# A change to a kernel

A Trainium2 kernel in raw Bass. Each change is traced through the code before it is run; then its result is given, and at the end why.

## The inputs

From the reference program:

~~~python
kernel_name = 'mk_audio_tower_d1_tok_audfeat1024_r4_3d0579'
~~~

The reference program's inputs, by name, type and shape:

~~~text
x: float32 [32, 128, 375]
L0_tok_W: float32 [256, 128]
L0_tok_b: float32 [256]
L0_attn_wq: float32 [256, 256]
L0_attn_bq: float32 [256]
L0_attn_wk: float32 [128, 256]
L0_attn_bk: float32 [128]
L0_attn_wv: float32 [128, 256]
L0_attn_bv: float32 [128]
L0_attn_wo: float32 [256, 256]
L0_attn_bo: float32 [256]
L0_attn_ln_g: float32 [256]
L0_attn_ln_b: float32 [256]
L0_ffn_w_gate: float32 [1024, 256]
L0_ffn_w_up: float32 [1024, 256]
L0_ffn_w_down: float32 [256, 1024]
~~~

## The kernel

This version passes the check below. Parts that the changes do not touch are left out, as marked.

~~~python
import concourse.bass as bass
from concourse import mybir
from contextlib import ExitStack
FP32 = mybir.dt.float32
BF16 = mybir.dt.bfloat16
ALU = mybir.AluOpType
ACT = mybir.ActivationFunctionType
AX = mybir.AxisListType
B, C, T = 32, 128, 375
E = 256
H, HK, D = 16, 8, 16
KV = HK * D
INNER = 1024
P = 125
TILES = T // P
HALVES = E // 128
QUADS = H // 4
STEPS = QUADS * TILES
PARTS = 3
Q_BLOCKS = (0, 0, 0, 1, 1, 2)
K_BLOCKS = (0, 1, 2, 0, 1, 0)
BLOCKS = len(Q_BLOCKS)
Q_RUNS = ((0, 0, 3), (3, 1, 2), (5, 2, 1))
K_RUNS = ((0, 3), (3, 2), (5, 1))
STACK_DMAS = 2
ROWS = BLOCKS * D
SHIFT_ROWS = ROWS + PARTS
HH = H // 2
NJ = INNER // 128
CHUNK = 512
ALPHA = 0.1
LN_EPS = 1e-5
MIN_AMAX = 1e-5
MAX_FACTOR = 127.0 / MIN_AMAX
MAGIC = 12582912.0
VEC = {"tok_b": (0, 256), "ln_g": (256, 512), "ln_b": (512, 768), "bo": (768, 1024), "bv": (1024, 1152)}
WQ, WK, WV, WO, WG, WU, WD = range(7)
SCORES, MAXIMA, PROJECT, EMBED, OUTPUT = 0, 1, 2, 3, -1
USES = [
# ... lines 40 to 59 left out
NAME_AT = {slot: name for slot, name, _ in USES}
STAGE_OF = {name: stage for _, name, stage in USES}
def live(it, stage):
    return not isinstance(it, int) or 0 <= it + stage < B
def clear_semaphores(nc, semaphores):
    with nc.Block() as block:
        @block.sync
        def _(sp):
            for s in semaphores:
                sp.sem_clear(s)
def wait_alone(engine, semaphore, value, passed):
    engine.wait_ge(semaphore, value)
    engine.sem_inc(passed, 1)
def run_iterations(engine, iteration):
    for it in range(-EMBED, 1):
        iteration(it, it % 2)
    with engine.Fori(0, (B - EMBED - 1) // 2) as pair:
        for e in range(2):
            iteration(pair * 2 + (1 + e), (1 + e) % 2)
    for it in range(B - EMBED, B + 1):
        iteration(it, it % 2)
def prepare_weights(nc, ins, w, gu_scratch, down_scratch, sem):
    qkv_t, wo_t, gu_t, down_t, tokw_t, vectors, qk_bias = ins
    with ExitStack() as ctx:
        sb = lambda n, s, d: ctx.enter_context(nc.sbuf_tensor(n, s, d))
        total_ps = ctx.enter_context(nc.psum_tensor("total_ps", [128, CHUNK], FP32))
# ... lines 86 to 136 left out
        def _(pool):
            nc.gpsimd.memset(ones[:, :], 1.0).then_inc(ones_set, 1)
            nc.gpsimd.memset(w.ident[:, :], 0.0).then_inc(ident_zero, 1)
            nc.gpsimd.memset(w.ident16[:, :], 0.0).then_inc(ident_zero, 1)
            nc.gpsimd.memset(w.decay[:, :], 1.0 - ALPHA)
            nc.gpsimd.memset(w.unit_step[:, :], 1.0 / 127.0)
            nc.gpsimd.memset(w.power[:, :], -0.5).then_inc(constants_set, 1)
            pool.wait_ge(ident_zero, 2)
            for m in (w.ident, w.ident16):
                nc.gpsimd.affine_select(out=m[:, :], in_=m[:, :], compare_op=ALU.not_equal, fill=1.0, base=0,
                                        pattern=[[-1, 128]], channel_multiplier=1).then_inc(constants_set, 1)
            pool.wait_ge(constants_set, 3)
        @block.tensor
        def _(pe):
            pe.wait_ge(ones_set, 1)
            pe.wait_ge(sums_ready, 7)
            nc.tensor.matmul(total_ps[:, 0:7], ones[:, :], sums[:, :], start=True, stop=True).then_inc(total_ready, 1)
# ... lines 154 to 168 left out
        def _(dve):
            seen = set()
            for i, src, _, _, load in pieces:
                if load not in seen:
                    seen.add(load)
                    dve.wait_ge(loaded[load], 16)
                if i not in (WU, WD):
                    nc.vector.tensor_reduce(sums[:, i:i + 1], src, axis=AX.XY, op=ALU.add,
                                            apply_absolute_value=True).then_inc(sums_ready, 1)
            dve.wait_ge(halves_ready, 4)
            nc.vector.tensor_tensor(sums[:, WU:WD + 1], half_sums[:, 0:4:2], half_sums[:, 1:4:2], ALU.add)\
                .then_inc(sums_ready, 2)
            dve.wait_ge(total_ready, 1)
# ... lines 182 to 186 left out
            nc.vector.reciprocal(inverse[:, :], w.scale[:, :]).then_inc(vector_step, 1)
            nc.vector.tensor_scalar(w.step[:, :], w.scale[:, :], 1.0 / 127.0, None, ALU.mult)
            dve.wait_ge(vector_step, 2)
            for i in (WG, WU, WD):
                nc.vector.tensor_scalar(src_of[i], src_of[i], inverse[:, i:i + 1], 1.0, ALU.mult, ALU.min)\
                    .then_inc(big_clipped, 1)
                dve.wait_ge(big_clipped, i - WG + 1)
                nc.vector.tensor_scalar(src_of[i], src_of[i], -1.0, MAGIC, ALU.max, ALU.add).then_inc(big_step, 1)
            small = (WQ, WK, WV, WO)
            for i in small:
# ... lines 197 to 199 left out
            for i in small:
                last = nc.vector.tensor_scalar(src_of[i], src_of[i], -1.0, MAGIC, ALU.max, ALU.add)
            last.then_inc(vector_step, 1)
            dve.wait_ge(vector_step, 4)
            for i in small:
                last = nc.vector.tensor_scalar(dst_of[i], src_of[i], -MAGIC, None, ALU.add)
            last.then_inc(vector_step, 1)
            dve.wait_ge(vector_step, 5)
def attention_stage(nc, x, w, resid, resid_sum, k_scratch, q_scratch, shift_scratch, sem):
    with ExitStack() as ctx:
        sb = lambda n, s, d: ctx.enter_context(nc.sbuf_tensor(n, s, d))
        vec = lambda n: w.vec[:, VEC[n][0]:VEC[n][1]]
        scores_ps = ctx.enter_context(nc.psum_tensor("scores_ps", [128, 2, 2, CHUNK], FP32))
        maxima_ps = ctx.enter_context(nc.psum_tensor("maxima_ps", [128, 2, CHUNK], FP32))
        heads_ps = ctx.enter_context(nc.psum_tensor("heads_ps", [128, CHUNK], FP32))
        work_ps = ctx.enter_context(nc.psum_tensor("work_ps", [128, CHUNK], FP32))
# ... lines 216 to 259 left out
        passed = sem("passed")
# ... lines 261 to 294 left out
        H_STEPS, A_STEPS, SPLIT_STEPS, SHIFT_STEPS = 2, 4, 4, 5
        SAVE_COUNT = 16 * len(Q_RUNS)
        tile_cols = lambda t: slice(P * t, P * (t + 1))
        def resid_tiles(b):
            return resid[:, bass.ds(b * TILES, TILES), :]
        def resid_tile(b, t, n=1):
            return resid[:, bass.ds(b * TILES + t, n), :]
        @block.sync
        def _(sp):
            def store_shift(half, b):
                wait_alone(sp, emptied[f"shift{half}"], b + 1, passed)
                if not isinstance(b, int) or b > 0:
                    wait_alone(sp, shift_loaded[half], b * 16, passed)
                sp.dma_start(shift_scratch[half], shift_t[half][:, :]).then_inc(shift_saved[half], 16)
            def load_shift(half, b, parity):
                wait_alone(sp, shift_saved[half], b * 16 + 16, passed)
                sp.dma_start(q_stack[parity][ROWS:SHIFT_ROWS, HH * half:HH * (half + 1), :],
                             shift_scratch[half].rearrange("(p h) n -> p h n", p=PARTS)).then_inc(shift_loaded[half], 16)
            def save_keys(b, parity):
                wait_alone(sp, split_step[0], b * SPLIT_STEPS + SPLIT_STEPS, passed)
                if not isinstance(b, int) or b > 1:
                    for half in range(2):
                        wait_alone(sp, stack_loaded[half], (b - 1) * (STACK_DMAS * 16), passed)
                for at, n in K_RUNS:
                    sp.dma_start(k_scratch[parity, at:at + n].rearrange("r d h n -> (d h) r n"), parts[:, 0, 0:n, :])\
                        .then_inc(parts_saved[0], 16)
            def save_queries(half, b, parity):
                wait_alone(sp, split_step[1 + half], b * SPLIT_STEPS + SPLIT_STEPS, passed)
                if not isinstance(b, int) or b > 1:
                    wait_alone(sp, stack_loaded[half], (b - 1) * (STACK_DMAS * 16), passed)
                for at, part, repeats in Q_RUNS:
                    sp.dma_start(q_scratch[parity, half, at:at + repeats].rearrange("r c n -> c r n"),
                                 parts[:, 1 + half, part, :].unsqueeze(1).broadcast_to((128, repeats, T)))\
                        .then_inc(parts_saved[1 + half], 16)
            def load_stack(half, b, parity):
                wait_alone(sp, parts_saved[0], (b + 1) * SAVE_COUNT, passed)
                wait_alone(sp, parts_saved[1 + half], (b + 1) * SAVE_COUNT, passed)
                heads, pairs = slice(HH * half, HH * (half + 1)), slice(HK // 2 * half, HK // 2 * (half + 1))
                sp.dma_start(q_stack[parity][0:ROWS, heads, :].rearrange("r h n -> r (h n)"),
                             q_scratch[parity, half].rearrange("r (d h) n -> (r d) (h n)", d=D)).then_inc(stack_loaded[half], 16)
                sp.dma_start(k_stack[parity][0:ROWS, pairs, :].rearrange("r h n -> r (h n)"),
                             k_scratch[parity, :, :, pairs, :].rearrange("r d h n -> (r d) (h n)")).then_inc(stack_loaded[half], 16)
# ... lines 337 to 364 left out
            def work_bank_free(name, it):
                order = [u[1] for u in USES]
                at = order.index(name)
                for back in range(1, len(order) + 1):
                    earlier = order[(at - back) % len(order)]
                    b = it - (1 if back > at else 0)
                    if live(b, STAGE_OF[earlier]):
                        pe.wait_ge(emptied[earlier], b + STAGE_OF[earlier] + 1)
                        return
            def turn(dst, src, ident):
                return nc.tensor.transpose(dst, src, ident)
# ... lines 376 to 423 left out
            def slot(i, it):
                if i in NAME_AT and live(it, STAGE_OF[NAME_AT[i]]):
                    work(NAME_AT[i], it)
# ... lines 427 to 495 left out
        def _(act):
            def exps(n, k, s):
                act.wait_ge(scores_ready[n], s * 2 + (k + 1))
                nc.scalar.activation(probs[:, n % TILES, 2 * k:2 * k + 2, :], scores_ps[0:P, k, :, 0:T], ACT.Exp,
                                     scale=float(D) ** -0.5).then_inc(probs_ready[n], 1)
            def copy_heads(q, b):
                act.wait_ge(heads_done[q], b + 1)
                if q == 0 and (not isinstance(b, int) or b > 0):
                    act.wait_ge(filled["back2"], b)
                nc.scalar.activation(heads_sb[:, q, :], heads_ps[:, 0:T], ACT.Copy).then_inc(heads_copied[q], 1)
            def empty(name, it):
                b = it + STAGE_OF[name]
                later = not isinstance(b, int) or b > 0
                act.wait_ge(filled[name], b + 1)
                if name in ("x0", "x1"):
# ... lines 511 to 513 left out
                elif name.startswith("qkv"):
                    t = int(name[3])
                    if t == 0:
                        if later:
                            act.wait_ge(v_scaled, b)
                    ins = nc.scalar.activation(qkv_tokens[:, t, :], work_ps[0:P, :], ACT.Copy, scale=token_scale[:, 0, t:t + 1])
                elif name in ("kT", "q0T", "q1T"):
                    i = ("kT", "q0T", "q1T").index(name)
                    if later:
                        act.wait_ge(split_step[i], b * SPLIT_STEPS)
                    ins = nc.scalar.activation(channels[:, i, :], work_ps[:, 0:T], ACT.Identity,
                                               bias=w.qk_bias[:, i:i + 1], scale=w.scale[:, (WK, WQ, WQ)[i]:(WK, WQ, WQ)[i] + 1])
                else:
                    half = int(name[5])
                    if later:
                        act.wait_ge(shift_saved[half], b * 16)
                    ins = nc.scalar.activation(
# ... lines 531 to 533 left out
            def centre(tiles, src, dst, negmean, done):
                for t in tiles:
                    nc.scalar.activation(dst(t), src(t), ACT.Identity, bias=negmean[:, t:t + 1]).then_inc(done, 1)
            def squares(tiles, src, out, junk, done):
                for t in tiles:
                    nc.scalar.activation(junk[:, t, :], src[:, t, :], ACT.Square, accum_out=out[:, t:t + 1])\
                        .then_inc(done, 1)
            def centre_heads(t, o):
                act.wait_ge(a_stat, o * TILES + t + 1)
                centre([t], lambda t: attn[:, t, :], lambda t: attn[:, t, :], a_negmean, a_centred_ready)
            def square_heads(t, o):
                act.wait_ge(a_centred_ready, o * TILES + t + 1)
                squares([t], attn, a_squares, square_junk[0], a_squares_ready)
            def centre_tokens(t, d):
                if t == 0:
                    wait_alone(act, h_stat, d + 1, passed)
                    if not isinstance(d, int) or d > 0:
                        wait_alone(act, filled["x1"], d, passed)
                centre([t], lambda t: resid_tile(d, t).rearrange("p a e -> p (a e)"),
                       lambda t: h_centred[:, t, :], h_negmean, h_centred_ready)
            def square_tokens(t, d):
                act.wait_ge(h_centred_ready, d * TILES + t + 1)
                squares([t], h_centred, h_squares, square_junk[1], h_squares_ready)
            def square_affine(t, o):
                if t == 0:
                    act.wait_ge(a_affine, o + 1)
                squares([t], attn, u_squares, square_junk[0], u_squares_ready)
# ... lines 561 to 573 left out
            def do_extras(n, k, it):
                for work, which, stage in extras.get((n, k), ()):
                    if live(it, stage):
                        work(which, it + stage)
            def slot(i, it):
                name = NAME_AT.get(i)
                if name and not name.startswith(("tok", "back", "wo")) and live(it, STAGE_OF[name]):
                    empty(name, it)
            def iteration(it, parity):
                for n in range(STEPS):
                    slot(2 * n, it)
                    if live(it, SCORES):
                        exps(n, 0, it + SCORES)
                    do_extras(n, 0, it)
                    slot(2 * n + 1, it)
                    if live(it, SCORES):
                        exps(n, 1, it + SCORES)
                    do_extras(n, 1, it)
            run_iterations(act, iteration)
        @block.vector
        def _(dve):
# ... lines 595 to 597 left out
            def maximum(n, u, m):
                q, t = divmod(n, TILES)
                if n % (STEPS // 2) == 0 and u == 0 and (not isinstance(m, int) or m > 0):
                    dve.wait_ge(shift_step[n // (STEPS // 2)], m * SHIFT_STEPS)
                dve.wait_ge(max_ready[n // 2], m * 8 + (4 * (n % 2) + u + 1))
                head = 4 * q + u
                nc.vector.tensor_reduce(maxima[:, t, head:head + 1], maxima_ps[0:P, u % 2, 0:T], axis=AX.X, op=ALU.max)\
                    .then_inc(max_taken[n // 2], 1)
            def scan(direction, d):
                decay = w.decay[:, :].broadcast_to((C, T))
                if direction == 0:
                    dve.wait_ge(x_loaded, d * 16 + 16)
                    nc.vector.tensor_scalar(x_ends[:, :], x_sb[:, 0:T:T - 1], 1.0 / ALPHA, None, ALU.mult)\
                        .then_inc(ends_ready, 1)
                    if not isinstance(d, int) or d > 0:
# ... lines 613 to 615 left out
                    nc.vector.tensor_tensor_scan(average[:, :], decay, x_sb[:, :], initial=x_ends[:, 0:1],
                                                 op0=ALU.mult, op1=ALU.add).then_inc(scanned, 1)
                else:
                    nc.vector.tensor_tensor_scan(backward[:, :][:, ::-1], decay, x_sb[:, :][:, ::-1],
                                                 initial=x_ends[:, 1:2], op0=ALU.mult, op1=ALU.add).then_inc(scanned, 1)
            def embed(name, d):
                if name == "tok01" and (not isinstance(d, int) or d > 0):
                    dve.wait_ge(h_centred_ready, d * TILES)
                dve.wait_ge(filled[name], d + 1)
                for i, t in enumerate((0, 1) if name == "tok01" else (2,)):
                    last = nc.vector.scalar_tensor_tensor(
                        out=resid_tile(d, t).rearrange("p a e -> p (a e)"), in0=work_ps[0:P, E * i:E * (i + 1)],
                        scalar=ALPHA / 2, in1=vec("tok_b"), op0=ALU.mult, op1=ALU.add, accum_out=h_sum[:, t:t + 1])
                last.then_inc(emptied[name], 1)
                if name == "tok2":
                    dve.wait_ge(emptied[name], d + 1)
                    nc.vector.tensor_scalar(h_negmean[:, :], h_sum[:, :], -1.0 / E, None, ALU.mult).then_inc(h_stat, 1)
            def take_heads(t, o):
                name = f"back{t}"
# ... lines 635 to 644 left out
                dve.wait_ge(emptied[name], o + 1)
                nc.vector.tensor_scalar(a_negmean[:, t:t + 1], a_sum[:, t:t + 1], -1.0 / E, None, ALU.mult)\
                    .then_inc(a_stat, 1)
            def project_out(name, o):
                dve.wait_ge(filled[name], o + 1)
                dve.wait_ge(bias_added, o + 1)
                for i, t in enumerate((0, 1) if name == "wo01" else (2,)):
                    tile = resid_tile(o, t).rearrange("p a e -> p (a e)")
                    last = nc.vector.scalar_tensor_tensor(
                        out=tile, in0=work_ps[0:P, E * i:E * (i + 1)], scalar=out_scale[:, 0, t:t + 1],
                        in1=tile, op0=ALU.mult, op1=ALU.add, accum_out=resid_sum[:, bass.ds(o * TILES + t, 1)])
                last.then_inc(emptied[name], 1)
            def largest(t, src, amax, inverse, done, b):
                nc.vector.tensor_reduce(amax[:, t:t + 1], src[:, t, :], axis=AX.X, op=ALU.max,
                                        apply_absolute_value=True).then_inc(done, 1)
                if t == TILES - 1:
                    dve.wait_ge(done, b * (TILES + 1) + TILES)
                    nc.vector.reciprocal(inverse, amax[:, :]).then_inc(done, 1)
            def scale_factors(small, gain, amax, scales, weight_steps, done, b):
                limit, top, inverse, factor = (small[:, small.shape[1] - 4 + i, :] for i in range(4))
                nc.vector.tensor_scalar(limit, gain, MAX_FACTOR, None, ALU.mult).then_inc(done, 1)
                nc.vector.tensor_tensor(top, gain, amax[:, :], ALU.mult).then_inc(done, 1)
                dve.wait_ge(done, b * 4 + 2)
                nc.vector.scalar_tensor_tensor(out=factor, in0=inverse, scalar=127.0, in1=limit,
                                               op0=ALU.mult, op1=ALU.min).then_inc(done, 1)
                n = weight_steps.shape[1]
                nc.vector.scalar_tensor_tensor(
                    out=scales, in0=top.unsqueeze(1).broadcast_to((P, n, TILES)), scalar=MIN_AMAX,
                    in1=weight_steps.unsqueeze(2).broadcast_to((P, n, TILES)), op0=ALU.max, op1=ALU.mult).then_inc(done, 1)
            def slot(i, it):
                name = NAME_AT.get(i)
                if not name or not live(it, STAGE_OF[name]):
                    return
                b = it + STAGE_OF[name]
                if name.startswith("tok"):
                    embed(name, b)
                elif name.startswith("back"):
                    take_heads(int(name[4]), b)
                elif name.startswith("wo"):
                    project_out(name, b)
            def scale_heads(t, o):
                if t == 0:
                    dve.wait_ge(a_step, o * A_STEPS + 2)
                nc.vector.scalar_tensor_tensor(out=attn[:, t, :], in0=attn[:, t, :], scalar=a_small[:, 1, t:t + 1],
                                               in1=vec("ln_g"), op0=ALU.mult, op1=ALU.mult).then_inc(a_multiplied, 1)
            def largest_head(t, o):
                if t == 0:
                    dve.wait_ge(a_affine, o + 1)
                largest(t, attn, u_amax, a_small[:, 6, :], u_amax_ready, o)
            def largest_token(t, d):
                dve.wait_ge(h_centred_ready, d * TILES + t + 1)
                if t == 0 and (not isinstance(d, int) or d > 0):
                    dve.wait_ge(h_scaled, d * 4)
                largest(t, h_centred, h_amax, h_small[:, 4, :], h_amax_ready, d)
            def head_factors(_, o):
                dve.wait_ge(a_step, o * A_STEPS + A_STEPS)
                scale_factors(a_small, a_small[:, 3, :], u_amax, out_scale[:, :, :], w.step[0:P, WO:WO + 1], a_scaled, o)
            def token_factors(_, d):
                dve.wait_ge(h_step, d * H_STEPS + H_STEPS)
                if not isinstance(d, int) or d > 0:
                    dve.wait_ge(emptied["qkv2"], d)
                scale_factors(h_small, h_small[:, 1, :], h_amax, token_scale[:, :, :], w.unit_step[0:P, :], h_scaled, d)
# ... lines 707 to 711 left out
                (6, 0): [(scale_heads, 1, OUTPUT)],
                (7, 1): [(largest_head, 0, OUTPUT), (largest_head, 1, OUTPUT)],
                (7, 3): [(largest_head, 2, OUTPUT), (largest_token, 1, EMBED)],
                (8, 0): [(largest_token, 0, EMBED)],
                (8, 3): [(head_factors, 0, OUTPUT)],
                (10, 0): [(largest_token, 2, EMBED)],
                (10, 1): [(token_factors, 0, EMBED)],
            }
            def iteration(it, parity):
                for n in range(STEPS):
                    slot(2 * n, it)
                    for u in range(4):
                        if u == 2:
                            slot(2 * n + 1, it)
                        if live(it, MAXIMA):
                            maximum(n, u, it + MAXIMA)
                        for work, which, stage in extras.get((n, u), ()):
                            if live(it, stage):
                                work(which, it + stage)
            run_iterations(dve, iteration)
        @block.gpsimd
        def _(pool):
            ts, tt = nc.gpsimd.tensor_scalar, nc.gpsimd.tensor_tensor
            half_power = w.power[:, :]
            for p in range(2):
                nc.gpsimd.memset(k_stack[p][ROWS:SHIFT_ROWS, :, :], 1.0).then_inc(rows_of_ones, 1)
            pool.wait_ge(rows_of_ones, 2)
            def scale_values(m, parity):
                wait_alone(pool, emptied["qkv2"], m + 1, passed)
                if not isinstance(m, int) or m > 1:
                    wait_alone(pool, heads_done[QUADS - 1], m - 1, passed)
                heads = values[parity][:, :, :, 0:D]
                ts(heads, qkv_tokens[:, :, E + KV:E + 2 * KV].rearrange("p t (h d) -> p t h d", d=D),
                   w.scale[0:P, WV:WV + 1], 0.0, ALU.mult, ALU.add).then_inc(v_scaled, 1)
            def add_value_bias(m, parity):
                heads = values[parity][:, :, :, 0:D]
                wait_alone(pool, v_scaled, m + 1, passed)
                tt(heads, heads,
                   vec("bv").rearrange("p (h d) -> p h d", d=D).unsqueeze(1).broadcast_to((P, TILES, HK, D)),
                   ALU.add).then_inc(v_ready, 1)
            def split_shift(half, b):
                step = lambda k: b * SHIFT_STEPS + k
                done = shift_step[half]
                part = lambda i: shift_parts[:, half, :, i, :]
                wait_alone(pool, max_taken[STEPS // 4 - 1 if half == 0 else STEPS // 2 - 1], b * 8 + 8, passed)
                if not isinstance(b, int) or b > 0:
                    wait_alone(pool, filled[f"shift{half}"], b, passed)
                ts(shift_rest[:, :, :], maxima[:, :, HH * half:HH * (half + 1)], -1.0, 0.0, ALU.mult, ALU.add).then_inc(done, 1)
                wait_alone(pool, done, step(1), passed)
                ts(part(0), shift_rest[:, :, :], 1.0, 0.0, ALU.mult, ALU.add).then_inc(done, 1)
                wait_alone(pool, done, step(2), passed)
                tt(shift_rest[:, :, :], shift_rest[:, :, :], part(0), ALU.subtract).then_inc(done, 1)
                wait_alone(pool, done, step(3), passed)
                ts(part(1), shift_rest[:, :, :], 1.0, 0.0, ALU.mult, ALU.add).then_inc(done, 1)
                wait_alone(pool, done, step(4), passed)
                tt(part(2), shift_rest[:, :, :], part(1), ALU.subtract).then_inc(done, 1)
            def split_parts(i, b):
                name = ("kT", "q0T", "q1T")[i]
                step = lambda k: b * SPLIT_STEPS + k
                wait_alone(pool, emptied[name], b + 1, passed)
                if not isinstance(b, int) or b > 0:
                    wait_alone(pool, parts_saved[i], b * SAVE_COUNT, passed)
                ts(parts[:, i, 0, :], channels[:, i, :], 1.0, 0.0, ALU.mult, ALU.add).then_inc(split_step[i], 1)
                wait_alone(pool, split_step[i], step(1), passed)
                tt(channels[:, i, :], channels[:, i, :], parts[:, i, 0, :], ALU.subtract).then_inc(split_step[i], 1)
                wait_alone(pool, split_step[i], step(2), passed)
                ts(parts[:, i, 1, :], channels[:, i, :], 1.0, 0.0, ALU.mult, ALU.add).then_inc(split_step[i], 1)
                wait_alone(pool, split_step[i], step(3), passed)
                tt(parts[:, i, 2, :], channels[:, i, :], parts[:, i, 1, :], ALU.subtract).then_inc(split_step[i], 1)
            def gain_of_tokens(c):
                wait_alone(pool, h_squares_ready, c * TILES + TILES, passed)
                ts(h_small[:, 0, :], h_squares[:, :], (1.0 + LN_EPS) / E, LN_EPS * LN_EPS, ALU.mult, ALU.add)\
                    .then_inc(h_step, 1)
                pool.wait_ge(h_step, c * H_STEPS + 1)
                tt(h_small[:, 1, :], h_small[:, 0, :], half_power, ALU.pow).then_inc(h_step, 1)
            def quantise_tokens(c):
                wait_alone(pool, h_scaled, c * 4 + 4, passed)
                for t in range(TILES):
                    last = ts(h_centred[:, t, :], h_centred[:, t, :], h_small[:, 5, t:t + 1], MAGIC, ALU.mult, ALU.add)
                last.then_inc(h_quantised, 1)
            def gain_of_norm(o):
                wait_alone(pool, a_squares_ready, o * TILES + TILES, passed)
                ts(a_small[:, 0, :], a_squares[:, :], 1.0 / E, LN_EPS, ALU.mult, ALU.add).then_inc(a_step, 1)
                pool.wait_ge(a_step, o * A_STEPS + 1)
                tt(a_small[:, 1, :], a_small[:, 0, :], half_power, ALU.pow).then_inc(a_step, 1)
            def add_norm_bias(o):
                pool.wait_ge(a_multiplied, o * TILES + TILES)
                tt(attn[:, :, :], attn[:, :, :], vec("ln_b").unsqueeze(1).broadcast_to((P, TILES, E)), ALU.add)\
                    .then_inc(a_affine, 1)
            def gain_of_heads(o):
                wait_alone(pool, u_squares_ready, o * TILES + TILES, passed)
                ts(a_small[:, 2, :], u_squares[:, :], 1.0 / E, LN_EPS, ALU.mult, ALU.add).then_inc(a_step, 1)
                pool.wait_ge(a_step, o * A_STEPS + 3)
                tt(a_small[:, 3, :], a_small[:, 2, :], half_power, ALU.pow).then_inc(a_step, 1)
            def quantise_heads(o):
                wait_alone(pool, a_scaled, o * 4 + 4, passed)
                for t in range(TILES):
                    last = ts(attn[:, t, :], attn[:, t, :], a_small[:, 7, t:t + 1], MAGIC, ALU.mult, ALU.add)
                last.then_inc(a_quantised, 1)
            def add_scans(d):
                pool.wait_ge(scanned, d * 2 + 2)
                tt(average[:, :], average[:, :], backward[:, :], ALU.add).then_inc(average_ready, 1)
            def add_bias(o):
                tt(resid_tiles(o), resid_tiles(o), vec("bo").unsqueeze(1).broadcast_to((P, TILES, E)),
                   ALU.add).then_inc(bias_added, 1)
            def iteration(it, parity):
                o, s, m, c, d = it + OUTPUT, it + SCORES, it + MAXIMA, it + PROJECT, it + EMBED
                if live(it, SCORES):
                    split_shift(1, s)
                if live(it, MAXIMA):
                    scale_values(m, 1 - parity)
                    split_parts(2, m)
                    add_value_bias(m, 1 - parity)
                if live(it, EMBED):
                    add_scans(d)
                if live(it, OUTPUT):
                    add_bias(o)
                    gain_of_norm(o)
                if live(it, PROJECT):
                    split_parts(0, c)
                if live(it, OUTPUT):
                    add_norm_bias(o)
                if live(it, MAXIMA):
                    split_shift(0, m)
                if live(it, PROJECT):
                    split_parts(1, c)
                if live(it, OUTPUT):
                    gain_of_heads(o)
                    quantise_heads(o)
                if live(it, EMBED):
                    gain_of_tokens(d)
                    quantise_tokens(d)
            run_iterations(pool, iteration)
def feed_forward_stage(nc, w, resid, resid_sum, gu_scratch, down_scratch, out):
    with ExitStack() as ctx:
        sb = lambda n, s, d: ctx.enter_context(nc.sbuf_tensor(n, s, d))
        semaphores = []
        def sem(name):
            semaphores.append(ctx.enter_context(nc.semaphore(name)))
            return semaphores[-1]
        gate_up_ps = ctx.enter_context(nc.psum_tensor("gate_up_ps", [128, 2, 2, CHUNK], FP32))
        turned_ps = ctx.enter_context(nc.psum_tensor("turned_ps", [128, 2, CHUNK], FP32))
        x_ps = ctx.enter_context(nc.psum_tensor("x_ps", [128, CHUNK], FP32))
        down_ps = ctx.enter_context(nc.psum_tensor("down_ps", [128, CHUNK], FP32))
        gu = sb("f_gu", [128, HALVES, 2 * INNER], BF16)
        down_w = sb("f_down", [128, NJ, E], BF16)
        junk = sb("f_junk", [P, TILES, E], BF16)
        x_negmean = sb("f_x_negmean", [P, B * TILES], FP32)
        x_centred = sb("f_x_centred", [P, TILES, E], FP32)
        x_squares = sb("f_x_squares", [P, TILES], FP32)
        x_amax = sb("f_x_amax", [P, TILES], FP32)
        x_small = sb("f_x_small", [P, 6, TILES], FP32)
        x_ints = sb("f_x_ints", [P, TILES, E], FP32)
        gate_up_scale = [sb(f"f_gate_up_scale{p}", [P, 2, TILES], FP32) for p in range(2)]
        x_ints_t = [sb(f"f_x_ints_t{p}", [128, HALVES, T], BF16) for p in range(2)]
        silu = sb("f_silu", [P, 2, CHUNK], FP32)
        product = sb("f_product", [P, TILES, INNER], FP32)
        product_amax = sb("f_product_amax", [P, TILES], FP32)
        product_small = sb("f_product_small", [P, 2, TILES], FP32)
        down_scale = sb("f_down_scale", [P, TILES], FP32)
        product_ints = sb("f_product_ints", [P, TILES, INNER], FP32)
        product_t = sb("f_product_t", [128, NJ, P], BF16)
        result = [sb(f"f_result{p}", [P, TILES, E], FP32) for p in range(2)]
        weights_loaded = sem("f_weights_loaded")
        passed = sem("f_passed")
        negmean_ready = sem("f_negmean_ready")
        centred_ready = sem("f_centred_ready")
        squares_ready = sem("f_squares_ready")
        amax_ready = sem("f_amax_ready")
        x_step = sem("f_x_step")
        factor_ready = sem("f_factor_ready")
        top_ready = sem("f_top_ready")
        x_quantised = sem("f_x_quantised")
        scales_ready = sem("f_scales_ready")
        x_turned = sem("f_x_turned")
        x_copied = sem("f_x_copied")
        gate_up_ready = sem("f_gate_up_ready")
        silu_ready = sem("f_silu_ready")
        product_ready = sem("f_product_ready")
        product_amax_ready = sem("f_product_amax_ready")
        product_step = sem("f_product_step")
        product_quantised = sem("f_product_quantised")
        turned = sem("f_turned")
        copied = sem("f_copied")
        down_ready = sem("f_down_ready")
        result_ready = sem("f_result_ready")
        saved = [sem(f"f_saved{p}") for p in range(2)]
        clear_semaphores(nc, semaphores)
        block = ctx.enter_context(nc.Block())
        FINISH, GATE, TURN, NORM = -1, 0, 1, 2
        tile_cols = lambda t: slice(P * t, P * (t + 1))
        later = lambda b: not isinstance(b, int) or b > 0
        def resid_tile(b, t):
            return resid[:, bass.ds(b * TILES + t, 1), :].rearrange("p a e -> p (a e)")
        def run(engine, iteration):
            for it in range(-NORM, 1):
                iteration(it, it % 2)
            with engine.Fori(0, (B - NORM - 2) // 2) as pair:
                for e in range(2):
                    iteration(pair * 2 + (1 + e), (1 + e) % 2)
            for it in range(B - NORM - 1, B + 1):
                iteration(it, it % 2)
        def finishing(t, it):
            return (it, 0) if t == 2 else (it - 1, t + 1)
        @block.sync
        def _(sp):
            def iteration(it, parity):
                if live(it, FINISH):
                    b = it + FINISH
                    wait_alone(sp, result_ready, b * TILES + TILES, passed)
                    sp.dma_start(out[bass.ds(b, 1)].rearrange("a (t p) e -> p (a t) e", p=P), result[1 - parity][:, :, :])\
                        .then_inc(saved[1 - parity], 16)
            sp.dma_start(gu[:, :, :], gu_scratch).then_inc(weights_loaded, 16)
            sp.dma_start(down_w[:, :, :], down_scratch).then_inc(weights_loaded, 16)
            run(sp, iteration)
            for p in range(2):
                sp.wait_ge(saved[p], 16 * (B // 2))
        @block.tensor
        def _(pe):
            def gate_up(b, t, c, parity):
                if c == 0 and t == 0:
                    pe.wait_ge(x_copied, b * 2 + 2)
                before = 2 * t + c - 1
                if t > 0 or later(b):
                    pe.wait_ge(silu_ready, b * 6 + before)
                    pe.wait_ge(product_ready, b * 6 + before)
                for which in range(2):
                    for half in range(HALVES):
                        c0 = which * INNER + c * CHUNK
                        last = nc.tensor.matmul(gate_up_ps[0:P, c, which, :], x_ints_t[parity][:, half, tile_cols(t)],
                                                gu[:, half, c0:c0 + CHUNK], start=(half == 0), stop=(half == HALVES - 1))
                last.then_inc(gate_up_ready, 1)
            def turn_product(b, t):
                pe.wait_ge(product_quantised, b * TILES + (t + 1))
                if t > 0 or later(b):
                    pe.wait_ge(copied, b * TILES + t)
                for i in range(2):
                    for j in range(NJ // 2):
                        c0 = 128 * (NJ // 2 * i + j)
                        last = nc.tensor.transpose(turned_ps[:, i, P * j:P * (j + 1)], product_ints[:, t, c0:c0 + 128],
                                                   w.ident[0:P, 0:P])
                last.then_inc(turned, 1)
            def down(b, t):
                pe.wait_ge(copied, b * TILES + (t + 1))
                if t > 0 or later(b):
                    pe.wait_ge(result_ready, b * TILES + t)
                for j in range(NJ):
                    last = nc.tensor.matmul(down_ps[0:P, 0:E], product_t[:, j, :], down_w[:, j, :],
                                            start=(j == 0), stop=(j == NJ - 1))
                last.then_inc(down_ready, 1)
            def turn_x(half, b):
                if half == 0:
                    pe.wait_ge(x_quantised, b + 1)
                    if later(b):
                        pe.wait_ge(x_copied, b * 2)
                else:
                    pe.wait_ge(x_copied, b * 2 + 1)
                for t in range(TILES):
                    last = nc.tensor.transpose(x_ps[:, tile_cols(t)], x_ints[:, t, 128 * half:128 * (half + 1)],
                                               w.ident[0:P, 0:P])
                last.then_inc(x_turned, 1)
            def iteration(it, parity):
                for t in range(TILES):
                    fb, ft = finishing(t, it)
                    if live(fb, 0):
                        turn_product(fb, ft)
                    if t == TILES - 1 and live(it, TURN):
                        turn_x(0, it + TURN)
                    if live(it, GATE):
                        gate_up(it, t, 0, parity)
                    if live(it, GATE):
                        gate_up(it, t, 1, parity)
                    if t == TILES - 1 and live(it, TURN):
                        turn_x(1, it + TURN)
                    if live(fb, 0):
                        down(fb, ft)
            pe.wait_ge(weights_loaded, 32)
            run(pe, iteration)
        @block.scalar
        def _(act):
            def gate(b, t, c, parity):
                act.wait_ge(gate_up_ready, b * 6 + (2 * t + c + 1))
                if c == 0 and t == 0:
                    act.wait_ge(scales_ready, b + 1)
                if t > 0 or later(b):
                    act.wait_ge(product_ready, b * 6 + (2 * t + c - 1))
                nc.scalar.activation(silu[:, c, :], gate_up_ps[0:P, c, 0, :], ACT.Silu,
                                     scale=gate_up_scale[parity][:, 0, t:t + 1]).then_inc(silu_ready, 1)
            def copy_turned(b, t):
                act.wait_ge(turned, b * TILES + (t + 1))
                if t > 0 or later(b):
                    act.wait_ge(down_ready, b * TILES + t)
                nc.scalar.activation(product_t[:, :, :].rearrange("p (i j) n -> p i (j n)", i=2),
                                     turned_ps[:, :, 0:P * NJ // 2], ACT.Copy, bias=-MAGIC).then_inc(copied, 1)
            def copy_x(half, b, parity):
                act.wait_ge(x_turned, b * 2 + (half + 1))
                nc.scalar.activation(x_ints_t[parity][:, half, :], x_ps[:, 0:T], ACT.Copy, bias=-MAGIC)\
                    .then_inc(x_copied, 1)
            def norm(t, b):
                if t == 1:
                    if not later(b):
                        act.wait_ge(negmean_ready, 1)
                    if later(b):
                        wait_alone(act, x_quantised, b, passed)
                    for i in range(TILES):
                        last = nc.scalar.activation(x_centred[:, i, :], resid_tile(b, i), ACT.Identity,
                                                    bias=x_negmean[:, bass.ds(b * TILES + i, 1)])
                    last.then_inc(centred_ready, 1)
                elif t == 2:
                    act.wait_ge(centred_ready, b + 1)
                    for i in range(TILES):
                        last = nc.scalar.activation(junk[:, i, :], x_centred[:, i, :], ACT.Square,
                                                    accum_out=x_squares[:, i:i + 1])
                    last.then_inc(squares_ready, 1)
            def iteration(it, parity):
                for t in range(TILES):
                    fb, ft = finishing(t, it)
                    if live(fb, 0):
                        copy_turned(fb, ft)
                    if t == TILES - 1 and live(it, TURN):
                        copy_x(0, it + TURN, 1 - parity)
                    if live(it, GATE):
                        gate(it, t, 0, parity)
                    if live(it, GATE):
                        gate(it, t, 1, parity)
                    if t == TILES - 1 and live(it, TURN):
                        copy_x(1, it + TURN, 1 - parity)
                    if live(it, NORM):
                        norm(t, it + NORM)
            run(act, iteration)
        @block.vector
        def _(dve):
            def multiply(b, t, c, parity):
                dve.wait_ge(silu_ready, b * 6 + (2 * t + c + 1))
                if c == 0 and t == 0:
                    dve.wait_ge(scales_ready, b + 1)
                if c == 0 and later(b):
                    dve.wait_ge(product_quantised, b * TILES + (t - 2))
                nc.vector.scalar_tensor_tensor(
                    out=product[:, t, CHUNK * c:CHUNK * (c + 1)], in0=gate_up_ps[0:P, c, 1, :],
                    scalar=gate_up_scale[parity][:, 1, t:t + 1], in1=silu[:, c, :], op0=ALU.mult, op1=ALU.mult)\
                    .then_inc(product_ready, 1)
            def largest(b, t):
                dve.wait_ge(product_ready, b * 6 + (2 * t + 2))
                col = slice(t, t + 1)
                nc.vector.tensor_reduce(product_amax[:, col], product[:, t, :], axis=AX.X, op=ALU.max,
                                        apply_absolute_value=True).then_inc(product_amax_ready, 1)
                dve.wait_ge(product_amax_ready, b * TILES + (t + 1))
                nc.vector.reciprocal(product_small[:, 0, col], product_amax[:, col]).then_inc(product_step, 1)
                nc.vector.tensor_scalar(down_scale[:, col], product_amax[:, col], MIN_AMAX, w.step[0:P, WD:WD + 1],
                                        ALU.max, ALU.mult)
                dve.wait_ge(product_step, b * 6 + (2 * t + 1))
                nc.vector.tensor_scalar(product_small[:, 1, col], product_small[:, 0, col], 127.0, MAX_FACTOR,
                                        ALU.mult, ALU.min).then_inc(product_step, 1)
            def finish(b, t, parity):
                dve.wait_ge(down_ready, b * TILES + (t + 1))
                if t == 0 and (not isinstance(b, int) or b > 1):
                    dve.wait_ge(saved[parity], (b - parity) * 8)
                nc.vector.scalar_tensor_tensor(out=result[parity][:, t, :], in0=down_ps[0:P, 0:E], scalar=down_scale[:, t:t + 1],
                                               in1=resid_tile(b, t), op0=ALU.mult, op1=ALU.add).then_inc(result_ready, 1)
            def norm(t, b):
                if t == 1:
                    dve.wait_ge(centred_ready, b + 1)
                    nc.vector.tensor_reduce(x_amax[:, :], x_centred[:, :, :], axis=AX.X, op=ALU.max,
                                            apply_absolute_value=True).then_inc(amax_ready, 1)
                    dve.wait_ge(amax_ready, b * 2 + 1)
                    nc.vector.reciprocal(x_small[:, 4, :], x_amax[:, :]).then_inc(amax_ready, 1)
            def scale_x(b, parity):
                limit, top, inverse, factor = (x_small[:, i, :] for i in range(2, 6))
                gain = x_small[:, 1, :]
                dve.wait_ge(x_step, b * 2 + 2)
                nc.vector.tensor_tensor(top, gain, x_amax[:, :], ALU.mult).then_inc(top_ready, 1)
                nc.vector.tensor_scalar(limit, gain, MAX_FACTOR, None, ALU.mult).then_inc(factor_ready, 1)
                dve.wait_ge(factor_ready, b * 2 + 1)
                nc.vector.scalar_tensor_tensor(out=factor, in0=inverse, scalar=127.0, in1=limit,
                                               op0=ALU.mult, op1=ALU.min).then_inc(factor_ready, 1)
                dve.wait_ge(top_ready, b + 1)
                if not isinstance(b, int) or b > 1:
                    dve.wait_ge(silu_ready, (b - 1) * 6)
                nc.vector.scalar_tensor_tensor(
                    out=gate_up_scale[parity][:, :, :], in0=top.unsqueeze(1).broadcast_to((P, 2, TILES)), scalar=MIN_AMAX,
                    in1=w.step[0:P, WG:WU + 1].unsqueeze(2).broadcast_to((P, 2, TILES)), op0=ALU.max, op1=ALU.mult)\
                    .then_inc(scales_ready, 1)
            nc.vector.tensor_scalar(x_negmean[:, :], resid_sum[:, :], -1.0 / E, None, ALU.mult).then_inc(negmean_ready, 1)
            def iteration(it, parity):
                for t in range(TILES):
                    fb, ft = finishing(t, it)
                    if live(it, GATE):
                        multiply(it, t, 0, parity)
                        multiply(it, t, 1, parity)
                    if live(it, GATE):
                        largest(it, t)
                    if live(fb, 0):
                        finish(fb, ft, parity if t == TILES - 1 else 1 - parity)
                    if live(it, NORM):
                        norm(t, it + NORM)
                    if t == 0 and live(it, TURN):
                        scale_x(it + TURN, 1 - parity)
            run(dve, iteration)
        @block.gpsimd
        def _(pool):
            ts, tt = nc.gpsimd.tensor_scalar, nc.gpsimd.tensor_tensor
            def quantise_product(b, t):
                wait_alone(pool, product_step, b * 6 + (2 * t + 2), passed)
                if later(b):
                    wait_alone(pool, turned, b * TILES + (t - 2), passed)
                ts(product_ints[:, t, :], product[:, t, :], product_small[:, 1, t:t + 1], MAGIC, ALU.mult, ALU.add)\
                    .then_inc(product_quantised, 1)
            def gain_of_x(b):
                wait_alone(pool, squares_ready, b + 1, passed)
                ts(x_small[:, 0, :], x_squares[:, :], 1.0 / E, LN_EPS, ALU.mult, ALU.add).then_inc(x_step, 1)
                pool.wait_ge(x_step, b * 2 + 1)
                tt(x_small[:, 1, :], x_small[:, 0, :], w.power[:, :], ALU.pow).then_inc(x_step, 1)
            def quantise_x(b):
                wait_alone(pool, factor_ready, b * 2 + 2, passed)
                if later(b):
                    wait_alone(pool, x_turned, b * 2, passed)
                for t in range(TILES):
                    last = ts(x_ints[:, t, :], x_centred[:, t, :], x_small[:, 5, t:t + 1], MAGIC, ALU.mult, ALU.add)
                last.then_inc(x_quantised, 1)
            def iteration(it, parity):
                for t in range(TILES):
                    if live(it, GATE):
                        quantise_product(it, t)
                    if t == 0 and live(it, TURN):
                        quantise_x(it + TURN)
                if live(it, NORM):
                    gain_of_x(it + NORM)
            run(pool, iteration)
class Weights:
    pass
def audio_tower_kernel(nc, x, tokw_t, qkv_t, wo_t, gu_t, down_t, vectors, qk_bias, out):
    w = Weights()
    k_scratch = nc.dram_tensor("k_scratch", (2, BLOCKS, D, HK, T), BF16, kind="Internal").ap()
    q_scratch = nc.dram_tensor("q_scratch", (2, 2, BLOCKS, E // 2, T), BF16, kind="Internal").ap()
    shift_scratch = nc.dram_tensor("shift_scratch", (2, PARTS * HH, T), BF16, kind="Internal").ap()
    gu_scratch = nc.dram_tensor("gu_scratch", (128, HALVES, 2 * INNER), BF16, kind="Internal").ap()
    down_scratch = nc.dram_tensor("down_scratch", (128, NJ, E), BF16, kind="Internal").ap()
    with ExitStack() as ctx:
        sb = lambda n, s, d: ctx.enter_context(nc.sbuf_tensor(n, s, d))
        w.qkv = sb("w_qkv", [128, HALVES, E + 2 * KV], BF16)
        w.wo = sb("w_wo", [128, HALVES, E], BF16)
        w.tokw = sb("w_tok", [C, E], FP32)
        w.vec = sb("w_vec", [P, vectors.shape[1]], FP32)
        w.qk_bias = sb("w_qk_bias", [128, 3], FP32)
        w.scale = sb("w_scale", [128, 7], FP32)
        w.step = sb("w_step", [128, 7], FP32)
        w.ident = sb("w_ident", [128, 128], FP32)
        w.ident16 = sb("w_ident16", [128, 128], BF16)
        w.unit_step = sb("w_unit_step", [128, 1], FP32)
        w.decay = sb("w_decay", [C, 1], FP32)
        w.power = sb("w_power", [P, TILES], FP32)
        resid = sb("resid", [P, B * TILES, E], FP32)
        resid_sum = sb("resid_sum", [P, B * TILES], FP32)
        with ExitStack() as first_stages:
            sem = lambda n: first_stages.enter_context(nc.semaphore(n))
            prepare_weights(nc, (qkv_t, wo_t, gu_t, down_t, tokw_t, vectors, qk_bias), w, gu_scratch, down_scratch, sem)
            attention_stage(nc, x, w, resid, resid_sum, k_scratch, q_scratch, shift_scratch, sem)
        feed_forward_stage(nc, w, resid, resid_sum, gu_scratch, down_scratch, out)
def kernel(**inputs):
    import numpy as np
    import concourse.bacc as bacc
    from concourse.bass_utils import run_bass_kernel_spmd
    a = {k: np.asarray(v) for k, v in inputs.items()}
    g = lambda n: a["L0_attn_" + n]
    by_channel = lambda m: m.reshape((-1, HH, D) + m.shape[1:]).swapaxes(1, 2).reshape(m.shape)
    row = lambda *xs: np.ascontiguousarray(np.concatenate(xs)[None, :])
    arrays = {
        "x": np.ascontiguousarray(a["x"]),
        "tokw_t": np.ascontiguousarray(a["L0_tok_W"].T),
        "qkv_t": np.ascontiguousarray(np.concatenate([by_channel(g("wq")), by_channel(g("wk")), g("wv")]).T),
        "wo_t": np.ascontiguousarray(g("wo").T),
        "gu_t": np.ascontiguousarray(np.concatenate([a["L0_ffn_w_gate"], a["L0_ffn_w_up"]]).T),
        "down_t": np.ascontiguousarray(a["L0_ffn_w_down"].T),
        "vectors": row(a["L0_tok_b"], g("ln_g"), g("ln_b"), g("bo"), g("bv")),
        "qk_bias": np.ascontiguousarray(np.concatenate([by_channel(g("bk")), by_channel(g("bq"))]).reshape(3, 128).T),
    }
    nc = bacc.Bacc("TRN2", target_bir_lowering=False, num_devices=1)
    args = [nc.dram_tensor(n, v.shape, mybir.dt.from_np(v.dtype), kind="ExternalInput").ap() for n, v in arrays.items()]
    out = nc.dram_tensor("out", (B, T, E), FP32, kind="ExternalOutput").ap()
    audio_tower_kernel(nc, *args, out)
    result = run_bass_kernel_spmd(nc, [arrays], core_ids=[0])
    return result.results[0]["out"]
~~~

## The check

Each version is built for the chip and then run in the instruction-level simulator with its race detector on. The run must end, and the outputs must be finite and agree with the reference within bounds. A version can fail by a data race, a semaphore race, a deadlock, NaN or inf, wrong values, a read of memory that it has not written, or a refusal by the build. The simulator fills memory that was never written with NaN and refuses most reads of bytes that still belong to an earlier tile.

## Change 1, to the kernel above

~~~diff
--- before.py
+++ after.py
@@ -899,6 +899,7 @@
         clear_semaphores(nc, semaphores)
         block = ctx.enter_context(nc.Block())
         FINISH, GATE, TURN, NORM = -1, 0, 1, 2
+        X_STEPS = 3
         tile_cols = lambda t: slice(P * t, P * (t + 1))
         later = lambda b: not isinstance(b, int) or b > 0
         def resid_tile(b, t):
@@ -1079,12 +1080,11 @@
             def scale_x(b, parity):
                 limit, top, inverse, factor = (x_small[:, i, :] for i in range(2, 6))
                 gain = x_small[:, 1, :]
-                dve.wait_ge(x_step, b * 2 + 2)
-                nc.vector.tensor_tensor(top, gain, x_amax[:, :], ALU.mult).then_inc(top_ready, 1)
-                nc.vector.tensor_scalar(limit, gain, MAX_FACTOR, None, ALU.mult).then_inc(factor_ready, 1)
-                dve.wait_ge(factor_ready, b * 2 + 1)
+                dve.wait_ge(x_step, b * X_STEPS + X_STEPS)
+                dve.wait_ge(amax_ready, b * 2 + 2)
                 nc.vector.scalar_tensor_tensor(out=factor, in0=inverse, scalar=127.0, in1=limit,
                                                op0=ALU.mult, op1=ALU.min).then_inc(factor_ready, 1)
+                nc.vector.tensor_tensor(top, gain, x_amax[:, :], ALU.mult).then_inc(top_ready, 1)
                 dve.wait_ge(top_ready, b + 1)
                 if not isinstance(b, int) or b > 1:
                     dve.wait_ge(silu_ready, (b - 1) * 6)
@@ -1120,10 +1120,12 @@
             def gain_of_x(b):
                 wait_alone(pool, squares_ready, b + 1, passed)
                 ts(x_small[:, 0, :], x_squares[:, :], 1.0 / E, LN_EPS, ALU.mult, ALU.add).then_inc(x_step, 1)
-                pool.wait_ge(x_step, b * 2 + 1)
+                pool.wait_ge(x_step, b * X_STEPS + 1)
                 tt(x_small[:, 1, :], x_small[:, 0, :], w.power[:, :], ALU.pow).then_inc(x_step, 1)
+                wait_alone(pool, x_step, b * X_STEPS + 2, passed)
+                ts(x_small[:, 2, :], x_small[:, 1, :], MAX_FACTOR, 0.0, ALU.mult, ALU.add).then_inc(x_step, 1)
             def quantise_x(b):
-                wait_alone(pool, factor_ready, b * 2 + 2, passed)
+                wait_alone(pool, factor_ready, b + 1, passed)
                 if later(b):
                     wait_alone(pool, x_turned, b * 2, passed)
                 for t in range(TILES):
~~~

### Trace

1. The hunks, in order.
 - Hunk 1 adds the Python constant `X_STEPS = 3`.
 - Hunk 2 (`scale_x`, Vector): the wait on `x_step` becomes 3b+3 and a wait on `amax_ready` 2b+2 is added. The `limit` multiply goes, and with it the `factor_ready` wait 2b+1. `top` moves behind `factor`. `factor_ready` now rises once per b.
 - Hunk 3 (Pool): `gain_of_x` uses stride 3 and writes `x_small[:, 2, :]`. `quantise_x` waits for `factor_ready` b+1.

2. Do the `x_step` counts match? Each `gain_of_x(b)` makes three increments. For b=0, the waits are 1 and 2 on Pool and 3 on Vector. For b=1, they are 4, 5 and 6. For b=31, they are 94, 95 and 96, and 96 is the total. No wait on stride 2 is left. Each threshold is reached only by the increment it names, since Pool issues them in sequence with waits between the first two, and the third closes the group. This closes.

3. Do the `factor_ready` and `amax_ready` counts match? `factor` gives 1 at b=0 and 32 at b=31, and `quantise_x(b)` waits for b+1. `norm(1, b)` gives `amax_ready` 2b+1 and then 2b+2. It runs in iteration b-2, before `scale_x(b)` in iteration b-1. The new wait makes the reciprocal in slot 4 complete before `factor` reads it. There is no cycle.

4. Who writes `limit` before `factor` reads it? Pool writes slot 2 from slot 1 after `wait_alone(pool, x_step, b * X_STEPS + 2, passed)`, and its own increment reaches 3b+3, which Vector awaits. All operands are fp32 in SBUF with shape [125, 3], and GpSimd does not touch PSUM here. The product plus 0.0 gives the same finite limit as before.

5. Can Pool overwrite slot 2 too early? `quantise_x(b)` precedes `gain_of_x(b+1)` on Pool and waits for `factor_ready` b+1, raised by the reader of slot 2. At b=0 the threshold is 1, at b=15 it is 16. That wait closes the reuse.

6. Does the same wait protect slot 1, `gain`? Formerly both readers of `gain` stood in front of `factor`, which Pool awaited. Now `top` reads `gain` behind `factor`, and increments only `top_ready`. Pool never waits on `top_ready`, so another path is needed before `tt(x_small[:, 1, :], ...)` of b+1.

7. Middle trip, it=15. Vector runs `scale_x(16)` at t=0, including `dve.wait_ge(top_ready, 17)`, and only afterwards `largest(15, 1)`. Pool's `quantise_product(15, 1)` waits for `product_step` 94, raised by that call. Then `gain_of_x(17)` follows. `top(16)` is therefore complete before slot 1 is rewritten. It=0 has the same path through `product_step` 4. At it=30, `scale_x(31)` is the last and no `gain_of_x(32)` exists.

8. First trip with both stages, it=-1. `live(-1, GATE)` is false, so there is no `quantise_product`, no `multiply` and no `largest`. TURN handles b=0 and NORM handles b=1. Pool runs `quantise_x(0)`, which waits for `factor_ready` 1, then `gain_of_x(1)`, which waits for `squares_ready` 2.

9. Does `squares_ready` 2 bring in `top(0)`? ScalarE's `norm(1, 1)` waits for `x_quantised` 1, which comes from Pool's `quantise_x(0)`, and writes `x_centred`. `copy_x(0, 0)` and `copy_x(1, 0)` wait for `x_turned`. TensorE's `turn_x` waits for `x_quantised` and `x_copied`. `norm(2, 1)` waits for `centred_ready` 2 and gives `squares_ready` 2. None of these comes from Vector after `factor(0)`. `gain_of_x(1)` adds only its own `x_step` wait 4.

10. The two accesses are thus Vector's `top(0)` reading `x_small[:, 1, :]` and Pool's `pow` for b=1 writing it. The increment of `factor` says that `factor` has completed, not the instruction behind it. The Trainium skill's architecture page calls the engines independent processors that only semaphores order. The chain is long, so the read would normally come first in time, but no semaphore establishes that.

11. Remaining places. `x_amax` is rewritten by `norm(1, 1)` on Vector after the `top_ready` wait, so that reuse closes. Slot 5 is rewritten in `scale_x(b+1)` after `x_step` 3b+6, whose Pool chain passes `squares_ready` b+2 and hence `x_quantised` b+1. `gate_up_scale` keeps its `silu_ready` and `scales_ready` waits.

12. Weighing: counts, values and the new slot 2 hold, and the steady state is ordered through `product_step`. The warm-up trip it=-1 leaves the read of `gain` and its next write without an order on any schedule. The likely first failure is a data race on `x_small[:, 1, :]`. The remaining doubt is whether the detector reports a pair so far apart in time.

Verdict before the run: it fails with a data race (chance of passing: 21 in 100).

### Result

The version failed with a data race.

~~~text
RaceCondition: Single-core race (core 0)
WRITE(f_x_small) without proper synchronization with prior op READ(f_x_small) which is DVE instruction #2794, but this WRITE is only synchronized with DVE instructions through #2793.
Prior Instruction I-6679 : DVE TensorTensor out=[dt.float32@f_x_small_set+9:[[18, 125], [1, 3]]] in=[dt.float32@f_x_small_set+3:[[18, 125], [1, 3]], dt.float32@f_x_amax_set:[[3, 125], [1, 3]]] op=AluOpType.mult  update:S[f_top_ready]++1
Current Instruction I-7152 :  PL TensorTensor wait:S[f_x_step]>=4 out=[dt.float32@f_x_small_set+3:[[18, 125], [1, 3]]] in=[dt.float32@f_x_small_set:[[18, 125], [1, 3]], dt.float32@w_power_set:[[3, 125], [1, 3]]] op=AluOpType.pow  update:S[f_x_step]++1
~~~

## Trying a fix

Step 10 names this pair: DVE #2794 is `top(0)`, reading `gain` at offset 3; the Pool write waiting for `x_step` 4 is the `pow` for b=1. `factor(0)`, #2793, is all that Pool awaited. Moving `top` before `factor` lets the existing `factor_ready` wait cover both readers.

~~~diff
--- before.py
+++ after.py
@@ -1083,7 +1083,7 @@
                 dve.wait_ge(x_step, b * X_STEPS + X_STEPS)
                 dve.wait_ge(amax_ready, b * 2 + 2)
+                nc.vector.tensor_tensor(top, gain, x_amax[:, :], ALU.mult).then_inc(top_ready, 1)
                 nc.vector.scalar_tensor_tensor(out=factor, in0=inverse, scalar=127.0, in1=limit,
                                                op0=ALU.mult, op1=ALU.min).then_inc(factor_ready, 1)
-                nc.vector.tensor_tensor(top, gain, x_amax[:, :], ALU.mult).then_inc(top_ready, 1)
                 dve.wait_ge(top_ready, b + 1)
                 if not isinstance(b, int) or b > 1:
~~~

With `top` in front, Vector's prefix through `factor(b)` contains the last read of `gain`. `quantise_x(b)` awaits that prefix before `gain_of_x(b+1)` writes slots 1 and 2. Each semaphore keeps its count, no wait is added, and the `top_ready` wait still precedes `gate_up_scale`. `limit` remains on Pool. The remaining risk is a fault in the new `x_step` or `amax_ready` ordering that this race hid; both counts close on recounting. Chance of passing: 94 in 100.

The patched version passed the check.

The pass confirms that one wait on `factor_ready` covers both Vector instructions once `top` stands in front of `factor`; the patched version was not run on a chip. The patch cures the fault. It takes back only the change's reordering of the two, so `quantise_x` again waits for `top` too; Pool still computes `limit`. `scale_factors` needs no mending: its `top` and `limit` already precede `factor`.

## Why change 1 failed

A wait on the increment of another engine's compute instruction covers that instruction and the compute instructions in front of it on its engine, and nothing behind it. The message shows the rule at work, and the Trainium skill's architecture page calls unsynchronised access to the same memory a real hazard. In the passing kernel both readers of `gain` stood in front of `factor`, under the wait `b * 2 + 2`. Whether a chip would return a wrong `top` is not run.

The trace in hindsight. The forecast was right. Steps 9 and 10 decided it: the chain to `gain_of_x(1)` takes nothing from Vector after `factor(0)`. Step 7 rightly separated the middle trips, where `product_step` orders the read. The result settles the doubt in step 12: the detector does report a pair so far apart in time. The patched version's pass agrees with steps 2 to 5 on the counts and the new writer of slot 2.

To carry over. When an instruction is moved behind the one whose increment another engine waits for, list what it reads and writes, and look for a wait, direct or through other engines, that covers its completion before another engine writes what it reads or touches what it writes, in the warm-up trips as well as the steady state.
